# A change to a kernel

A Trainium2 kernel in raw Bass. Each change is traced through the code before it is run; then its result is given, and at the end why.

## The inputs

From the reference program:

~~~python
kernel_name = 'mk_seq_postln_d1_jaxref_r8_e00cc0'
~~~

The reference program's inputs, by name, type and shape:

~~~text
L0_attn_hidden_states: float32 [16, 256, 128]
L0_attn_in_w_cls: float32 [384, 128]
L0_attn_in_b_cls: float32 [384]
L0_attn_out_w_cls: float32 [128, 128]
L0_attn_out_b_cls: float32 [128]
L0_attn_in_w_loc: float32 [384, 128]
L0_attn_in_b_loc: float32 [384]
L0_attn_out_w_loc: float32 [128, 128]
L0_attn_out_b_loc: float32 [128]
L0_ffn_gate_w: float32 [64, 128]
L0_ffn_gate_bias: float32 [64]
L0_ffn_We_gate: float32 [64, 128, 64]
L0_ffn_We_up: float32 [64, 128, 64]
L0_ffn_We_down: float32 [64, 64, 128]
L0_ffn_Ws_gate: float32 [128, 64]
L0_ffn_Ws_up: float32 [128, 64]
L0_ffn_Ws_down: float32 [64, 128]
~~~

## The kernel

This version passes the check below. Parts that the changes do not touch are left out, as marked.

~~~python
import numpy as np
import concourse.bass as bass
from concourse import mybir
from contextlib import ExitStack
P = 128
BATCH, SEQ, E = 16, 256, 128
HEADS, DH, WIN = 16, 8, 16
NG, GH = 4, 4
TOK = BATCH * SEQ
NT = SEQ // P
QT = P - 2 * WIN
QN = [QT, QT, SEQ - 2 * QT]
NW = len(QN)
XW = QT * (NW - 1) + P
EXP, F, TOPK, NGRP, TOPG = 64, 64, 8, 8, 4
GS = EXP // NGRP
NPAIR = EXP // 2 + 1
QUARTERS = 4
QTOK = TOK // QUARTERS
SUB = 512
NSUB = QTOK // SUB
NEG = -1e30
EPS = 1e-5
ROUTE_SCALE = 2.5
SM_SCALE = 1.0 / float(np.sqrt(DH))
C_ID = 0
C_MQ = C_ID + P
C_MT = C_MQ + NW * P
C_SELM = C_MT + NW * QT
C_HEAD = C_SELM + NG * P
C_J = C_HEAD + HEADS
C_TOK = C_J + EXP + 2
C_C = C_TOK + NT * P
C_N = C_C + 3
B_QK, B_V, B_O, B_N = 0, 8 * P, 9 * P, 10 * P
W_QK = 0
W_V = W_QK + 8 * P
W_O, W_OC, W_QC, W_KC, W_VC = (W_V + P * n for n in range(1, 6))
W_G = W_VC + P
W_BQC, W_BKC, W_BVC = W_G + EXP, W_G + EXP + 1, W_G + EXP + 2
W_N = W_BVC + 1
def build(nc, x, wsmall, brows, gbias, wexp, consts, out):
    f32, f32r, bf16 = mybir.dt.float32, mybir.dt.float32r, mybir.dt.bfloat16
    ALU, ACT, AX = mybir.AluOpType, mybir.ActivationFunctionType, mybir.AxisListType
    ctx = ExitStack()
    with ctx:
        def sb(name, shape, dt=f32):
            return ctx.enter_context(nc.sbuf_tensor(name, shape, dt))
        def sem(name):
            return ctx.enter_context(nc.semaphore(name))
        def hold(eng):
            eng.sem_inc(holds, 1)
        cst = sb("cst", [P, C_N])
        wts = sb("wts", [P, W_N])
        x1_all = sb("x1_all", [P, TOK // P, E])
        x1Th = sb("x1Th", [P, TOK], f32r)
        x1Tl = sb("x1Tl", [P, TOK], f32r)
        wT_all = sb("wT_all", [P, TOK], f32r)
        ident_b = sb("ident_b", [P, P], bf16)
        maskq_b = sb("maskq_b", [P, NW, P], bf16)
        maskt_b = sb("maskt_b", [P, NW, QT], bf16)
        selm_b = sb("selm_b", [P, NG, P], bf16)
        tok_r = sb("tok_r", [4, NT, P], f32r)
        brow = sb("brow", [4, B_N])
        brow_h = sb("brow_h", [4, B_N], f32r)
        brow_r = sb("brow_r", [4, B_N], f32r)
        ones_r = sb("ones_r", [2, SEQ], f32r)
        gb = sb("gb", [P, EXP])
        neg_half = sb("neg_half", [P, 4])
        ident = cst[:, C_ID:C_ID + P]
        head_mask = cst[:, C_HEAD:C_HEAD + HEADS]
        jsel = cst[:, C_J:C_J + EXP + 2]
        c_q, c_k, c_b = (cst[:, C_C + n:C_C + n + 1] for n in range(3))
        xin = sb("xin", [P, 2, NT, E])
        xres = sb("xres", [P, NT, E])
        xT = sb("xT", [P, 2, XW])
        hi4 = sb("hi4", [P, 2 * SEQ], f32r)
        QB = sb("QB", [P, 2, NG, SEQ], f32r)
        KP = sb("KP", [P, 2, NG, XW], f32r)
        V = sb("V", [P, 2, NW, HEADS, 32])
        negm = sb("negm", [P, GH, NG])
        negmb = sb("negmb", [P, GH, 32], bf16)
        negmT = sb("negmT", [P, QT], bf16)
        Pe = sb("Pe", [P, GH, NG, QT])
        cu = sb("cu", [P, NG * QT])
        rec = sb("rec", [P, NG, GH])
        ctxn = sb("ctxn", [P, NG, GH, DH])
        ctxT = sb("ctxT", [P, SEQ])
        cq = sb("cq", [P, 1])
        qblk = sb("qblk", [P, HEADS])
        cqt = sb("cqt", [P, HEADS])
        cmax = sb("cmax", [HEADS, 2])
        ca = sb("ca", [HEADS, SEQ])
        csum = sb("csum", [HEADS, 2])
        cat = sb("cat", [P, NT, HEADS])
        cxb = sb("cxb", [P, HEADS])
        cmm = sb("cmm", [P, HEADS])
        cctx = sb("cctx", [P, 1])
        cpad = sb("cpad", [P, P])
        rr = sb("rr", [P, NT, E])
        st6 = sb("st6", [P, NT, 6])
        mv = sb("mv", [P, NT, 2])
        veps = sb("veps", [P, NT])
        rstd = sb("rstd", [P, NT])
        x1t = sb("x1t", [P, NT, E])
        x1Tf = sb("x1Tf", [P, SEQ])
        th = sb("th", [P, NT, EXP])
        sg = sb("sg", [P, NT, EXP])
        sc = sb("sc", [P, NT, EXP])
        g8 = sb("g8", [P, NT, NGRP, 8])
        gs = sb("gs", [P, NT, NGRP])
        grank = sb("grank", [P, NT, NGRP])
        gtop = sb("gtop", [P, NT, 8])
        gleft = sb("gleft", [P, NT, NGRP])
# ... lines 115 to 128 left out
        SG, SU, H = (V[:].rearrange("p i w h c -> p (i w h c)")[:, NSUB * SUB * n:NSUB * SUB * (n + 1)]
# ... lines 130 to 132 left out
        YT = sb("YT", [P, NSUB, SUB])
# ... lines 134 to 140 left out
        bank = [ctx.enter_context(nc.psum_tensor(f"bank{n}", [P, 512], f32)) for n in range(8)]
        bkF, bkB = bank[0], bank[1]
        S_bk, ST_bk = bank[2:4], bank[4:6]
        bkT, bkC = bank[6], bank[7]
        bkTb = bkT[:].bitcast(bf16)
# ... lines 146 to 151 left out
        cu_s, cr_s = sem("cu_s"), sem("cr_s")
        s_ps, smax, m_ps, m_sb = sem("s_ps"), sem("smax"), sem("m_ps"), sem("m_sb")
        st_ps, expd, pv_ps, cn, cT_ps = sem("st_ps"), sem("expd"), sem("pv_ps"), sem("cn"), sem("cT_ps")
        b_ps = sem("b_ps")
        wr_s, poolq = sem("wr_s"), sem("poolq")
        clsP, clsA, clsV = sem("clsP"), sem("clsA"), sem("clsV")
        mb_s, backq = sem("mb_s"), sem("backq")
        o_ps, dveq, var_s, pw_s, x1_s = sem("o_ps"), sem("dveq"), sem("var_s"), sem("pw_s"), sem("x1_s")
        x1T_ps, x1T_sb, g_ps, th_s, wc_s, w_ps, wT_s = (sem(n) for n in (
            "x1T_ps", "x1T_sb", "g_ps", "th_s", "wc_s", "w_ps", "wT_s"))
# ... lines 162 to 170 left out
        NQ = 4
        NS = NW * GH
        TRIOS = NPAIR // 3
        ATQ, BKQ = 10, 17
# ... lines 175 to 181 left out
            def load_x(b, u):
                sp.dma_start(xin[:, u], xv[b]).then_inc(ld_x, 16)
            def load_residual(b):
                sp.wait_ge(xfree, b + 1)
                hold(sp)
                sp.dma_start(xres[:], xv[b]).then_inc(ld_r, 16)
# ... lines 188 to 198 left out
            def load(j, n, pair):
                sp.wait_ge(wl_s, n)
                hold(sp)
                sp.wait_ge(ld_w, 16 * n)
                hold(sp)
                sp.dma_start(wraw[:, (j + 1) % 3], wexp[pair]).then_inc(ld_w, 16)
            ov = out.rearrange("(q t p) e -> q p t e", t=SUB // P, p=P)
            sp.dma_start(wraw[:, 0], wexp[0]).then_inc(ld_w, 16)
            def store(q, s):
                i = NSUB * q + s - NSUB
                sp.wait_ge(yo_s, i + 1)
                hold(sp)
                sp.wait_ge(st_o, 16 * i + 32)
                hold(sp)
                sp.dma_start(ov[i], yo[:, s]).then_inc(st_o, 16)
            def load_trio(q, k, stores):
                for j in range(3):
                    load(j, q * NPAIR + 3 * k + j + 1, 3 * k + j + 1)
                    if stores and j < NSUB:
                        store(q, j)
# ... lines 219 to 229 left out
        def _(pool):
# ... lines 231 to 233 left out
            pool.memset(V[:], 0.0).then_inc(pool_c, 1)
            pool.memset(negmb[:], 0.0).then_inc(pool_c, 1)
            pool.memset(gtop[:], 3e38).then_inc(pool_c, 1)
            pool.memset(ctxT[:], 0.0).then_inc(pool_c, 1)
# ... lines 238 to 263 left out
            def low_part(j, n, pair):
                pool.wait_ge(wh_s, n + 1)
                if pair is not None:
                    hold(pool)
                    pool.tensor_copy(wsel[:, j], jsel[:, bass.ds(2 * pair, 2)].unsqueeze(2)
                                     .broadcast_to((P, 2, F))).then_inc(wsel_s, 1)
                pool.tensor_tensor(wl[:, j], wraw[:, j], wh[:, j].bitcast(f32), ALU.subtract).then_inc(wl_s, 1)
            def low_hidden(j, s, n):
                pool.wait_ge(hh_s, NSUB * n + s + 1)
                pool.tensor_tensor(hl[:, j, s], H[:, s], hh[:, j, s].bitcast(f32),
                                   ALU.subtract).then_inc(hl_s, 1)
# ... lines 275 to 277 left out
            def trio(q, k, tail):
                for j in range(3):
                    n = q * NPAIR + 3 * k + j
                    low_part((j + 1) % 3, n + 1, 3 * k + j)
                    for s in range(NSUB):
                        low_hidden(j, s, n)
                        if tail and j > 0 and s == 0:
                            inverse_out(q, j - 1)
            def inverse_out(q, s):
                pool.wait_ge(yvar, NSUB * q + s - NSUB + 1)
                pool.tensor_tensor(yrs[:], yve[:], neg_half[:], ALU.pow).then_inc(ypw, 1)
# ... lines 289 to 293 left out
                    trio(q, k, False)
            for s in range(NSUB):
                inverse_out(QUARTERS, s)
        @block.scalar
        def _(act):
            act.wait_ge(ld_c, 64)
            act.activation(ident_b[:], ident, ACT.Copy).then_inc(cst_ok, 1)
            act.activation(maskq_b[:].rearrange("p w k -> p (w k)"), cst[:, C_MQ:C_MQ + NW * P], ACT.Copy).then_inc(cst_ok, 1)
            act.activation(maskt_b[:].rearrange("p w k -> p (w k)"), cst[:, C_MT:C_MT + NW * QT], ACT.Copy).then_inc(cst_ok, 1)
            act.activation(selm_b[:].rearrange("p w k -> p (w k)"), cst[:, C_SELM:C_SELM + NG * P], ACT.Copy).then_inc(cst_ok, 1)
            act.activation(tok_r[:].rearrange("p w k -> p (w k)"), cst[0:4, C_TOK:C_TOK + NT * P], ACT.Copy).then_inc(cst_ok, 1)
            act.activation(brow_h[:], brow[:], ACT.Copy).then_inc(cst_ok, 1)
            act.preload_act_table(ACT.Exp)
            act.sem_inc(expd, 2)
            act.sem_inc(cu_s, 1)
            act.sem_inc(cr_s, 1)
            act.sem_inc(th_s, 1)
            act.sem_inc(wT_s, 1)
            act.sem_inc(v_sb, 1)
            def x_rows(b, u):
                act.wait_ge(xT_ps, b + 1)
                act.activation(xT[:, u, WIN:WIN + SEQ], bkF[:, 0:SEQ], ACT.Copy).then_inc(xT_sb, 1)
            def high(b, k):
                act.wait_ge(qk_ps, NQ * b + k + 1)
                act.activation(hi4[:], bkF[:], ACT.Copy).then_inc(qk_hi, 1)
            def values(b, u):
                act.wait_ge(v_ps, b + 1)
                act.activation(V[:, u, :, :, 0:DH],
                               bkF[:, 0:NW * P].rearrange("p (w h d) -> p w h d", w=NW, h=HEADS),
                               ACT.Copy).then_inc(v_sb, 1)
            def max_row(b, t):
                act.wait_ge(m_ps, NW * b + t + 1)
                act.activation(negmT[:, 0:QN[t]], bkTb[:, 0:QN[t]], ACT.Copy).then_inc(m_sb, 1)
            def exps(b, t):
                for r in range(GH):
                    act.wait_ge(st_ps, NS * b + GH * t + r + 1)
                    act.activation(Pe[:, r, :, 0:QN[t]],
                                   ST_bk[r % 2][:, 0:NG * QN[t]].rearrange("p (g q) -> p g q", g=NG),
                                   ACT.Exp, scale=SM_SCALE).then_inc(expd, 1)
            def context(b, t):
                act.wait_ge(pv_ps, NW * b + t + 1)
                act.activation(cu[:, 0:NG * QN[t]], bkC[:, 0:NG * QN[t]], ACT.Copy).then_inc(cu_s, 1)
            def ctx_rows(b, t):
                act.wait_ge(cT_ps, NW * b + t + 1)
                lo = 1 if t == 0 else 0
                act.activation(ctxT[:, QT * t + lo:QT * t + QN[t]], bkT[:, lo:QN[t]],
                               ACT.Copy).then_inc(cr_s, 1)
            def x1_rows(b):
                act.wait_ge(x1T_ps, b + 1)
                act.activation(x1Tf[:], bkB[:, 0:SEQ], ACT.Copy).then_inc(x1T_sb, 1)
                act.activation(x1Th[:, bass.ds(SEQ * b, SEQ)], bkB[:, 0:SEQ], ACT.Copy).then_inc(x1T_sb, 1)
            def gate_tanh(b):
                act.wait_ge(g_ps, b + 1)
                act.activation(th[:].rearrange("p j e -> p (j e)"), bkB[:, 0:NT * EXP], ACT.Tanh,
                               scale=0.5).then_inc(th_s, 1)
            def route_rows(b):
                act.wait_ge(w_ps, b + 1)
                act.activation(wT_all[:, bass.ds(SEQ * b, SEQ)], bkB[:, 0:SEQ], ACT.Copy).then_inc(wT_s, 1)
            def batch(b, u, back, front):
                max_row(b, 0)
                if front:
                    x_rows(b + 1, 1 - u)
                exps(b, 0)
                max_row(b, 1)
                if back:
                    x1_rows(b - 1)
                if front:
                    high(b + 1, 0)
                if back:
                    gate_tanh(b - 1)
                act.wait_ge(clsP, 6 * b + 1)
                act.activation(cq[:], bkB[:, 0:1], ACT.Identity, bias=wts[:, W_BQC:W_BQC + 1]).then_inc(clsA, 1)
                context(b, 0)
                exps(b, 1)
                act.wait_ge(clsV, 7 * b + 3)
                act.activation(ca[:], bkB[0:HEADS, 0:SEQ], ACT.Exp, bias=cmax[:, 1:2], scale=SM_SCALE,
                               accum_out=csum[:, 0:1]).then_inc(clsA, 1)
                if front:
                    high(b + 1, 1)
                context(b, 1)
                ctx_rows(b, 0)
                max_row(b, 2)
                if front:
                    high(b + 1, 2)
                exps(b, 2)
                ctx_rows(b, 1)
                if front:
                    high(b + 1, 3)
                context(b, 2)
                if front:
                    values(b + 1, 1 - u)
                ctx_rows(b, 2)
                if back:
                    route_rows(b - 1)
            x_rows(0, 0)
            for k in range(NQ):
                high(0, k)
            values(0, 0)
            batch(0, 0, False, True)
            with act.Fori(0, BATCH // 2 - 1) as i:
                batch(2 * i + 1, 1, True, True)
                batch(2 * i + 2, 0, True, True)
            batch(BATCH - 1, 1, True, False)
            x1_rows(BATCH - 1)
            gate_tanh(BATCH - 1)
            route_rows(BATCH - 1)
            act.preload_act_table(ACT.Silu)
            act.sem_inc(sg_s, 2)
            act.sem_inc(yT_s, 2)
            def high_part(j, n):
                act.wait_ge(ld_w, 16 * n + 16)
                act.wait_ge(y_ps, NSUB * n + 1)
                act.activation(wh[:, j], wraw[:, j], ACT.Copy).then_inc(wh_s, 1)
            def hidden(s, n):
                act.wait_ge(g_ps2, NSUB * n + s + 1)
                act.wait_ge(su_s, NSUB * n + s + 1)
                act.activation(SG[:, s], G_bk[s][:], ACT.Silu).then_inc(sg_s, 1)
            def high_hidden(j, s, n):
                act.wait_ge(h_s, NSUB * n + s + 3)
                act.activation(hh[:, j, s], H[:, s], ACT.Copy).then_inc(hh_s, 1)
            high_part(0, 0)
            def out_rows(q, s):
                act.wait_ge(y_ps, NSUB * q * NPAIR + s + 4)
                act.activation(YT[:, s], Y_bk[s][:], ACT.Copy).then_inc(yT_s, 1)
            def trio(q, k, tail):
                for j in range(3):
                    n = q * NPAIR + 3 * k + j
                    hidden(0, n)
                    high_part((j + 1) % 3, n + 1)
                    if tail and j == 0:
                        out_rows(q, 0)
                    hidden(1, n)
                    if tail and j == 0:
                        out_rows(q, 1)
                    high_hidden(j, 0, n)
                    high_hidden(j, 1, n)
            with act.Fori(0, TRIOS) as k:
                trio(0, k, False)
            with act.Fori(1, QUARTERS) as q:
                trio(q, 0, True)
                with act.Fori(1, TRIOS) as k:
                    trio(q, k, False)
            for s in range(NSUB):
                out_rows(QUARTERS, s)
        @block.vector
        def _(dve):
            links = {}
            def link(ins, base, chain):
                links[chain] += 1
                ins.then_inc(chain, 1)
                dve.wait_ge(chain, base + links[chain])
            dve.wait_ge(cst_ok, 6)
            dve.scalar_tensor_tensor(brow_r[:], brow_h[:].bitcast(f32), c_b[0:4], brow[:],
                                     ALU.mult, ALU.add).then_inc(cst_ok, 1)
            dve.wait_ge(pool_c, 10)
            dve.sem_inc(smax, 2)
            dve.sem_inc(cn, 1)
            dve.sem_inc(xfree, 1)
            def rows_of(b, k, u):
                dve.wait_ge(qk_hi, NQ * b + k + 1)
                g = 2 * (k % 2)
                dst, c = (QB[:, u, g:g + 2, :], c_q) if k < 2 else (KP[:, u, g:g + 2, WIN:WIN + SEQ], c_k)
                dve.scalar_tensor_tensor(dst, hi4[:].bitcast(f32).rearrange("p (a s) -> p a s", a=2), c,
                                         bkF[:].rearrange("p (a s) -> p a s", a=2),
                                         ALU.mult, ALU.add).then_inc(qk_sb, 1)
            def maxima(b, t):
                n = QN[t]
                for r in range(GH):
                    dve.wait_ge(s_ps, NS * b + GH * t + r + 1)
                    dve.tensor_reduce(negm[0:n, r], S_bk[r % 2][0:n, :].rearrange("p (g k) -> p g k", g=NG),
                                      AX.X, ALU.max, negate=True).then_inc(smax, 1)
                dve.wait_ge(smax, NS * b + GH * (t + 1) + 2)
                link(dve.tensor_copy(negmb[0:n, :, 0:NG], negm[0:n]), ATQ * b, dveq)
                dve.tensor_tensor(negmb[0:n, :, NG:2 * NG], negm[0:n], negmb[0:n, :, 0:NG],
                                  ALU.subtract).then_inc(mb_s, 1)
            def normalise(b, t):
                n = QN[t]
                cv = bkT[0:n, :].rearrange("p (g r c) -> p g r c", g=NG, r=GH)
                dve.wait_ge(b_ps, NW * b + t + 1)
                link(dve.reciprocal(rec[0:n], cv[:, :, :, DH]), ATQ * b, dveq)
                dve.tensor_tensor(ctxn[0:n], cv[:, :, :, 0:DH],
                                  rec[0:n].unsqueeze(3).broadcast_to((n, NG, GH, DH)), ALU.mult).then_inc(cn, 1)
            def residual(b):
                base = BKQ * b
                dve.wait_ge(o_ps, b + 1)
                dve.wait_ge(ld_r, 16 * b + 16)
                dve.tensor_tensor(rr[:].rearrange("p j e -> p (j e)"), bkB[:, 0:NT * E],
                                  xres[:].rearrange("p j e -> p (j e)"), ALU.add).then_inc(xfree, 1)
                dve.wait_ge(xfree, b + 2)
                for j in range(NT):
                    last = dve.bn_stats(st6[:, j], rr[:, j])
                link(last, base, backq)
                hold(dve)
                for j in range(NT):
                    last = dve.bn_aggr(mv[:, j], st6[:, j])
                link(last, base, backq)
                dve.tensor_scalar(veps[:], mv[:, :, 1], EPS, None, ALU.add).then_inc(var_s, 1)
            def norm1(b):
                dve.wait_ge(pw_s, b + 1)
                dve.wait_ge(x1c_s, b + 1)
                for j in range(NT):
                    last = dve.tensor_scalar(x1t[:, j], rr[:, j], mv[:, j, 0:1], rstd[:, j:j + 1],
                                             ALU.subtract, ALU.mult)
                last.then_inc(x1_s, 1)
            def group_sums(b):
                base = BKQ * b
                dve.wait_ge(th_s, b + 2)
                link(dve.tensor_scalar(sg[:], th[:], 0.5, 0.5, ALU.mult, ALU.add), base, backq)
                link(dve.tensor_tensor(sc[:], sg[:], gb[:].unsqueeze(1).broadcast_to((P, NT, EXP)), ALU.add), base, backq)
                hold(dve)
                for j in range(NT):
                    for a in range(NGRP):
                        last = dve.max(g8[:, j, a], sc[:, j, GS * a:GS * (a + 1)])
                link(last, base, backq)
                link(dve.tensor_tensor(gs[:], g8[:, :, :, 0], g8[:, :, :, 1], ALU.add), base, backq)
            def keep_groups(b):
                base = BKQ * b
                hold(dve)
                for j in range(NT):
                    last = dve.max(grank[:, j], gs[:, j])
                link(last, base, backq)
                link(dve.tensor_copy(gtop[:, :, 0:TOPG], grank[:, :, 0:TOPG]), base, backq)
                hold(dve)
                for j in range(NT):
                    last = dve.match_replace(gleft[:, j], gtop[:, j], gs[:, j], -3e38)
                link(last, base, backq)
                link(dve.tensor_tensor(gout[:], gleft[:], gs[:], ALU.is_equal), base, backq)
                link(dve.scalar_tensor_tensor(msk[:].rearrange("p j (a s) -> p j a s", a=NGRP),
                                              gout[:].unsqueeze(3).broadcast_to((P, NT, NGRP, GS)), NEG,
                                              sc[:].rearrange("p j (a s) -> p j a s", a=NGRP),
                                              ALU.mult, ALU.add), base, backq)
            def top_experts(b):
                base = BKQ * b
                hold(dve)
                for j in range(NT):
                    last = dve.max(top[:, j], msk[:, j])
                link(last, base, backq)
                hold(dve)
                for j in range(NT):
                    last = dve.match_replace(rep[:, j], top[:, j], msk[:, j], -3e38)
                link(last, base, backq)
                link(dve.tensor_tensor(sel[:], rep[:], msk[:], ALU.not_equal), base, backq)
                link(dve.tensor_tensor(wun[:], sg[:], sel[:], ALU.mult), base, backq)
            def inverse_sums(b):
                base = BKQ * b
                link(dve.reduce_sum(wsum[:], wun[:], AX.X), base, backq)
                link(dve.tensor_scalar(wsum[:], wsum[:], 1e-20, None, ALU.add), base, backq)
                dve.reciprocal(wrec[:], wsum[:]).then_inc(wr_s, 1)
            def cls_max(b):
                dve.wait_ge(clsP, 6 * b + 3)
                link(dve.tensor_reduce(cmax[:, 0:1], bkB[0:HEADS, 0:SEQ], AX.X, ALU.max, negate=True), ATQ * b, dveq)
                dve.tensor_scalar(cmax[:, 1:2], cmax[:, 0:1], SM_SCALE, None, ALU.mult).then_inc(clsV, 1)
            def cls_probs(b):
                dve.wait_ge(clsA, 2 * b + 2)
                link(dve.reciprocal(csum[:, 1:2], csum[:, 0:1]), ATQ * b, dveq)
                dve.tensor_scalar(ca[:], ca[:], csum[:, 1:2], None, ALU.mult).then_inc(clsV, 1)
            def cls_ctx(b):
                dve.wait_ge(clsP, 6 * b + 6)
                link(dve.tensor_tensor(cmm[:], bkB[:, 0:HEADS], head_mask, ALU.mult), ATQ * b, dveq)
                link(dve.reduce_sum(cctx[:], cmm[:], AX.X), ATQ * b, dveq)
                dve.tensor_tensor(cpad[:, 0:1], cctx[:], wts[:, W_BVC:W_BVC + 1], ALU.add).then_inc(clsV, 1)
            def cls_copy(b, k, dst, cols):
                dve.wait_ge(clsP, 6 * b + k)
                dve.tensor_copy(dst, bkB[:, 0:cols]).then_inc(clsV, 1)
            def batch(b, u, back, front):
                links[dveq] = links[backq] = 0
                maxima(b, 0)
                maxima(b, 1)
                if back:
                    residual(b - 1)
                    norm1(b - 1)
                if front:
                    rows_of(b + 1, 0, 1 - u)
                maxima(b, 2)
                dve.wait_ge(clsA, 2 * b + 1)
                dve.tensor_scalar(qblk[:], head_mask, cq[:, 0:1], None, ALU.mult).then_inc(clsV, 1)
                if back:
                    group_sums(b - 1)
                cls_copy(b, 2, cqt[:], HEADS)
                normalise(b, 0)
                cls_max(b)
                if front:
                    rows_of(b + 1, 1, 1 - u)
                cls_probs(b)
                if back:
                    keep_groups(b - 1)
                cls_copy(b, 4, cat[:].rearrange("p j h -> p (j h)"), NT * HEADS)
                if front:
                    rows_of(b + 1, 2, 1 - u)
                cls_copy(b, 5, cxb[:], HEADS)
                normalise(b, 1)
                if back:
                    top_experts(b - 1)
                    inverse_sums(b - 1)
                cls_ctx(b)
                if front:
                    rows_of(b + 1, 3, 1 - u)
                normalise(b, 2)
                assert links[dveq] == ATQ and links[backq] in (0, BKQ), links
            for k in range(NQ):
                rows_of(0, k, 0)
            batch(0, 0, False, True)
            with dve.Fori(0, BATCH // 2 - 1) as i:
                batch(2 * i + 1, 1, True, True)
                batch(2 * i + 2, 0, True, True)
            batch(BATCH - 1, 1, True, False)
            links[backq] = 0
            for part in (residual, norm1, group_sums, keep_groups, top_experts, inverse_sums):
                part(BATCH - 1)
            dve.wait_ge(x1c_s, BATCH + 1)
            dve.sem_inc(su_s, 2)
            dve.sem_inc(h_s, 2)
            dve.sem_inc(yrr, 2)
            dve.sem_inc(st_o, 32)
            def hidden(s, n, routed):
                c = NSUB * n + s
                dve.wait_ge(sg_s, c + 3)
                dve.wait_ge(u_ps, c + 1)
                dve.tensor_tensor(SU[:, s], SG[:, s], U_bk[s][:], ALU.mult).then_inc(su_s, 1)
                dve.wait_ge(su_s, c + 3)
                dve.wait_ge(hl_s, c + 1)
                if routed is None:
                    dve.tensor_copy(H[:, s], SU[:, s]).then_inc(h_s, 1)
                else:
                    dve.wait_ge(w_b, routed + s + 1)
                    dve.tensor_tensor(H[:, s], SU[:, s], W_bk[s][:], ALU.mult).then_inc(h_s, 1)
            YL = 2
            def add_x1(q, s):
                i = NSUB * q + s - NSUB
                dve.wait_ge(yt_ps, i + 1)
                dve.tensor_tensor(yr[:, s], W_bk[s][:].rearrange("p (t e) -> p t e", e=E),
                                  x1_all[:, bass.ds((SUB // P) * i, SUB // P), :], ALU.add).then_inc(yrr, 1)
            def statistics(q, s):
                i = NSUB * q + s - NSUB
                links[yq] = 0
                dve.wait_ge(yrr, i + 3)
                for t in range(SUB // P):
                    last = dve.bn_stats(yst[:, t], yr[:, s, t])
                link(last, YL * i, yq)
                hold(dve)
                for t in range(SUB // P):
                    last = dve.bn_aggr(ymv[:, t], yst[:, t])
                link(last, YL * i, yq)
                dve.tensor_scalar(yve[:], ymv[:, :, 1], EPS, None, ALU.add).then_inc(yvar, 1)
            def finish(q, s):
                i = NSUB * q + s - NSUB
                dve.wait_ge(ypw, i + 1)
                dve.wait_ge(st_o, 16 * i + 16)
                for t in range(SUB // P):
                    last = dve.tensor_scalar(yo[:, s, t], yr[:, s, t], ymv[:, t, 0:1], yrs[:, t:t + 1],
                                             ALU.subtract, ALU.mult)
                last.then_inc(yo_s, 1)
                dve.wait_ge(yo_s, i + 1)
                hold(dve)
# ... lines 648 to 668 left out
            for s in range(NSUB):
                statistics(QUARTERS, s)
                finish(QUARTERS, s)
        @block.tensor
        def _(pe):
            def mm(o, a, b_, first, last):
                return pe.matmul(o, a, b_, start=first, stop=last)
            pe.wait_ge(cst_ok, 7)
            pe.wait_ge(pool_c, 10)
            def x_rows(b, u):
                pe.wait_ge(ld_x, 16 * b + 16)
                pe.wait_ge(v_sb, b + 1)
                for j in range(NT):
                    last = pe.transpose(bkF[:, P * j:P * (j + 1)], xin[:, u, j], ident)
                last.then_inc(xT_ps, 1)
            def project(b, u, k):
                if k == 0:
                    pe.wait_ge(xT_sb, b + 1)
                else:
                    pe.wait_ge(qk_sb, NQ * b + k)
                for m in range(2):
                    blk = 2 * k + m
                    o = bkF[:, SEQ * m:SEQ * (m + 1)]
                    mm(o, brow_r[0:2, B_QK + P * blk:B_QK + P * (blk + 1)], ones_r[:], True, False)
                    last = mm(o, wts[:, W_QK + P * blk:W_QK + P * (blk + 1)], xT[:, u, WIN:WIN + SEQ], False, True)
                last.then_inc(qk_ps, 1)
            def values(b, u):
                pe.wait_ge(qk_sb, NQ * b + NQ)
                for t in range(NW):
                    o = bkF[:, P * t:P * (t + 1)]
                    mm(o, ones_r[:, 0:P], brow_r[0:2, B_V:B_V + P], True, False)
                    last = mm(o, xT[:, u, QT * t:QT * t + P], wts[:, W_V:W_V + P], False, True)
                last.then_inc(v_ps, 1)
            def scores(b, u, t):
                n = QN[t]
                for r in range(GH):
                    i = NS * b + GH * t + r
                    pe.wait_ge(smax, i + 1)
                    hold(pe)
                    o = S_bk[r % 2]
                    mm(o[0:n, :].rearrange("p (g k) -> p g k", g=NG), ident_b[0:n, 0:n],
                       maskq_b[0:n, t].unsqueeze(1).broadcast_to((n, NG, P)), True, False)
                    for g in range(NG):
                        last = mm(o[0:n, P * g:P * (g + 1)], QB[32 * r:32 * r + 32, u, g, QT * t:QT * t + n],
                                  KP[32 * r:32 * r + 32, u, g, QT * t:QT * t + P], False, g == NG - 1)
                    last.then_inc(s_ps, 1)
            def max_rows(b, t):
                n = QN[t]
                pe.wait_ge(mb_s, NW * b + t + 1)
                if t != 1:
                    pe.wait_ge(cr_s, NW * b + (1 if t == 0 else 2))
                hold(pe)
                pe.transpose(bkTb[:, 0:n], negmb[0:n].rearrange("p r c -> p (r c)"),
                             ident_b[0:n, 0:n]).then_inc(m_ps, 1)
            def scores_t(b, u, t):
                n = QN[t]
                pe.wait_ge(m_sb, NW * b + t + 1)
                for r in range(GH):
                    pe.wait_ge(expd, NS * b + GH * t + r + 1)
                    o = ST_bk[r % 2]
                    rows = slice(32 * r, 32 * r + 32)
                    mm(o[:, 0:NG * n].rearrange("p (g q) -> p g q", g=NG), ident_b[:],
                       maskt_b[:, t, 0:n].unsqueeze(1).broadcast_to((P, NG, n)), True, False)
                    for g in range(NG):
                        mm(o[:, n * g:n * (g + 1)], selm_b[rows, g], negmT[rows, 0:n], False, False)
                        last = mm(o[:, n * g:n * (g + 1)], KP[rows, u, g, QT * t:QT * t + P],
                                  QB[rows, u, g, QT * t:QT * t + n], False, g == NG - 1)
                    last.then_inc(st_ps, 1)
            def pv(b, u, t):
                n = QN[t]
                pe.wait_ge(cu_s, NW * b + t + 1)
                pe.wait_ge(v_sb, b + 2)
                for r in range(GH):
                    pe.wait_ge(expd, NS * b + GH * t + r + 3)
                    for g in range(NG):
                        last = mm(bkC[32 * r:32 * r + 32, n * g:n * (g + 1)],
                                  V[:, u, t, NG * g + r], Pe[:, r, g, 0:n], True, True)
                last.then_inc(pv_ps, 1)
            def by_queries(b, t):
                n = QN[t]
                pe.wait_ge(cu_s, NW * b + t + 2)
                if t < NW - 1:
                    pe.wait_ge(m_sb, NW * b + t + 2)
                else:
                    pe.wait_ge(cr_s, NW * b + t + 1)
                if n < QT:
                    hold(pe)
                for g in range(NG):
                    last = pe.transpose(bkT[0:n, P * g:P * (g + 1)], cu[:, n * g:n * (g + 1)], ident)
                last.then_inc(b_ps, 1)
            def ctx_t(b, t):
                n = QN[t]
                pe.wait_ge(cn, NW * b + t + 2)
                hold(pe)
                pe.transpose(bkT[:, 0:n], ctxn[0:n].rearrange("p g r d -> p (g r d)"),
                             ident[0:n, 0:n]).then_inc(cT_ps, 1)
            def out_proj(b):
                pe.wait_ge(cr_s, NW * (b + 1) + 1)
                pe.wait_ge(clsV, 7 * b + 7)
                pe.wait_ge(wT_s, b + 1)
                for j in range(NT):
                    o = bkB[:, P * j:P * (j + 1)]
                    mm(o, tok_r[:, j], brow_r[:, B_O:B_O + P], True, False)
                    if j == 0:
                        mm(o, cpad[:], wts[:, W_OC:W_OC + P], False, False)
                    last = mm(o, ctxT[:, P * j:P * (j + 1)], wts[:, W_O:W_O + P], False, True)
                last.then_inc(o_ps, 1)
            def x1_rows(b):
                pe.wait_ge(x1_s, b + 1)
                for j in range(NT):
                    last = pe.transpose(bkB[:, P * j:P * (j + 1)], x1t[:, j], ident)
                last.then_inc(x1T_ps, 1)
            def gate(b):
                pe.wait_ge(x1T_sb, 2 * b + 2)
                for j in range(NT):
                    last = mm(bkB[:, EXP * j:EXP * (j + 1)], x1Tf[:, P * j:P * (j + 1)],
                              wts[:, W_G:W_G + EXP], True, True)
                last.then_inc(g_ps, 1)
            def route_rows(b, cls):
                pe.wait_ge(wc_s, b + 1)
                if cls:
                    pe.wait_ge(clsV, 7 * b + 14)
                for j in range(NT):
                    last = pe.transpose(bkB[:, P * j:P * (j + 1)],
                                        wcat[:, j].bitcast(f32).rearrange("p a e -> p (a e)"), ident)
                last.then_inc(w_ps, 1)
            def cls_q(b, u):
                pe.wait_ge(th_s, b + 1)
                mm(bkB[:, 0:1], wts[:, W_QC:W_QC + P], xT[:, u, WIN:WIN + 1], True, True).then_inc(clsP, 1)
            def cls_qk(b):
                pe.wait_ge(clsV, 7 * b + 1)
                mm(bkB[:, 0:HEADS], wts[:, W_KC:W_KC + P], qblk[:], True, True).then_inc(clsP, 1)
            def cls_scores(b, u):
                pe.wait_ge(clsV, 7 * b + 2)
                mm(bkB[0:HEADS, 0:SEQ], cqt[:], xT[:, u, WIN:WIN + SEQ], True, False)
                mm(bkB[0:HEADS, 0:SEQ], qblk[:], wts[:, W_BKC:W_BKC + 1].broadcast_to((P, SEQ)),
                   False, True).then_inc(clsP, 1)
            def cls_t(b):
                pe.wait_ge(clsV, 7 * b + 4)
                hold(pe)
                for j in range(NT):
                    last = pe.transpose(bkB[:, HEADS * j:HEADS * (j + 1)], ca[:, P * j:P * (j + 1)],
                                        ident[0:HEADS, 0:HEADS])
                last.then_inc(clsP, 1)
            def cls_mean(b, u):
                pe.wait_ge(clsV, 7 * b + 5)
                for j in range(NT):
                    last = mm(bkB[:, 0:HEADS], xin[:, u, j], cat[:, j], j == 0, j == NT - 1)
                last.then_inc(clsP, 1)
            def cls_ctx(b):
                pe.wait_ge(clsV, 7 * b + 6)
                mm(bkB[:, 0:HEADS], wts[:, W_VC:W_VC + P], cxb[:], True, True).then_inc(clsP, 1)
            def batch(b, u, back, front):
                if back:
                    out_proj(b - 1)
                max_rows(b, 0)
                scores(b, u, 1)
                if front:
                    x_rows(b + 1, 1 - u)
                scores_t(b, u, 0)
                max_rows(b, 1)
                if back:
                    x1_rows(b - 1)
                if front:
                    project(b + 1, 1 - u, 0)
                if back:
                    gate(b - 1)
                scores(b, u, 2)
                cls_q(b, u)
                pv(b, u, 0)
                cls_qk(b)
                scores_t(b, u, 1)
                by_queries(b, 0)
                cls_scores(b, u)
                if front:
                    project(b + 1, 1 - u, 1)
                pv(b, u, 1)
                ctx_t(b, 0)
                cls_t(b)
                if front:
                    project(b + 1, 1 - u, 2)
                max_rows(b, 2)
                cls_mean(b, u)
                by_queries(b, 1)
                scores_t(b, u, 2)
                ctx_t(b, 1)
                cls_ctx(b)
                if front:
                    project(b + 1, 1 - u, 3)
                pv(b, u, 2)
                if front:
                    values(b + 1, 1 - u)
                by_queries(b, 2)
                if front:
                    scores(b + 1, 1 - u, 0)
                ctx_t(b, 2)
                if back:
                    route_rows(b - 1, True)
            x_rows(0, 0)
            for k in range(NQ):
                project(0, 0, k)
            values(0, 0)
            scores(0, 0, 0)
            batch(0, 0, False, True)
            with pe.Fori(0, BATCH // 2 - 1) as i:
                batch(2 * i + 1, 1, True, True)
                batch(2 * i + 2, 0, True, True)
            batch(BATCH - 1, 1, True, False)
            out_proj(BATCH - 1)
            x1_rows(BATCH - 1)
            gate(BATCH - 1)
            route_rows(BATCH - 1, False)
            pe.wait_ge(wT_s, BATCH + 1)
            pe.wait_ge(x1l_s, BATCH)
            pe.wait_ge(smax, NS * BATCH + 2)
            pe.wait_ge(cn, NW * BATCH + 1)
            pe.sem_inc(y_ps, 5)
            def gate_up(j, s, q, n):
                c = NSUB * n + s
                xs = bass.ds(QTOK * q + SUB * s, SUB)
                pe.wait_ge(sg_s, c + 1)
                if s == 0:
                    pe.wait_ge(wl_s, n + 3)
                mm(G_bk[s][:], wh[:, j, 0], x1Th[:, xs], True, False)
                mm(G_bk[s][:], wh[:, j, 0], x1Tl[:, xs], False, False)
                mm(G_bk[s][:], wl[:, j, 0], x1Th[:, xs], False, True).then_inc(g_ps2, 1)
                pe.wait_ge(su_s, c + 1)
                mm(U_bk[s][:], wh[:, j, 1], x1Th[:, xs], True, False)
                mm(U_bk[s][:], wh[:, j, 1], x1Tl[:, xs], False, False)
                mm(U_bk[s][:], wl[:, j, 1], x1Th[:, xs], False, True).then_inc(u_ps, 1)
            def shares(j, s, q, n, tail):
                pe.wait_ge(h_s, NSUB * n + s + 1)
                if s == 0:
                    pe.wait_ge(wsel_s, n)
                if tail:
                    pe.wait_ge(yrr, NSUB * q + s + 1)
                mm(W_bk[s][:], wsel[:, j].rearrange("p a f -> p (a f)"),
                   wT_all[:, bass.ds(QTOK * q + SUB * s, SUB)], True, True).then_inc(w_b, 1)
            def down(j, s, q, n, first, last):
                c = NSUB * n + s
                if first:
                    pe.wait_ge(yT_s, NSUB * q + s + 1)
                pe.wait_ge(hh_s, c + 1)
                mm(Y_bk[s][:], wh[:, j, 2], hh[:, j, s], first, False)
                mm(Y_bk[s][:], wl[:, j, 2], hh[:, j, s], False, False)
                pe.wait_ge(hl_s, c + 3)
                mm(Y_bk[s][:], wh[:, j, 2], hl[:, j, s], False, last).then_inc(y_ps, 1)
            def by_tokens(q, s):
                pe.wait_ge(yT_s, NSUB * q + s + 1)
                pe.wait_ge(h_s, NSUB * NPAIR * q + s + 1)
                for t in range(SUB // P):
                    last = pe.transpose(W_bk[s][:, P * t:P * (t + 1)], YT[:, s, P * t:P * (t + 1)], ident)
                last.then_inc(yt_ps, 1)
# ... lines 922 to 950 left out
def layouts(a):
    def f(n):
        return np.ascontiguousarray(np.asarray(a[n]))
    e = E
    wl_, bl = f("L0_attn_in_w_loc"), f("L0_attn_in_b_loc")
# ... lines 956 to 958 left out
    for part in range(2):
        for g in range(NG):
            for r in range(GH):
                h = NG * g + r
                rows = slice(part * e + DH * h, part * e + DH * (h + 1))
# ... lines 964 to 983 left out
    we[1:NPAIR, :, 2] = f("L0_ffn_We_down").reshape(EXP // 2, P, P)
    return {"x": f("L0_attn_hidden_states").reshape(TOK, E), "wsmall": ws, "brows": br,
            "gbias": f("L0_ffn_gate_bias"), "wexp": we, "consts": constants()}
def constants():
    c = np.zeros((P, C_N), np.float32)
    c[:, C_ID:C_ID + P] = np.eye(P)
    i, j = np.arange(QT)[:, None], np.arange(P)[None]
    for t in range(NW):
        key = QT * t - WIN + j
        ok = (j - i >= 0) & (j - i <= 2 * WIN) & (key >= 1) & (key < SEQ)
        m = np.where(ok, 0.0, NEG)
        c[0:QT, C_MQ + P * t:C_MQ + P * (t + 1)] = m
        c[:, C_MT + QT * t:C_MT + QT * (t + 1)] = m.T
    for r in range(GH):
        for g in range(NG):
            c[32 * r + g, C_SELM + P * g:C_SELM + P * (g + 1)] = 1
# ... lines 1000 to 1008 left out
    c[:4, C_C + 2] = [0, -1, 0, -1]
    return c
def kernel(**inputs):
    import concourse.bacc as _bacc
    from concourse.bass_utils import run_bass_kernel_spmd as _run
    nc = _bacc.Bacc("TRN2", target_bir_lowering=False, num_devices=1)
    arrays = layouts(inputs)
    args = [nc.dram_tensor(f"in_{n}", a.shape, mybir.dt.float32, kind="ExternalInput").ap()
            for n, a in arrays.items()]
    args.append(nc.dram_tensor("out_0", (TOK, E), mybir.dt.float32, kind="ExternalOutput").ap())
    build(nc, *args)
    r = _run(nc, [{f"in_{n}": a for n, a in arrays.items()}], core_ids=[0])
    return r.results[0]["out_0"].reshape(BATCH, SEQ, E)
~~~

## The check

Each version is built for the chip and then run in the instruction-level simulator with its race detector on. The run must end, and the outputs must be finite and agree with the reference within bounds. A version can fail by a data race, a semaphore race, a deadlock, NaN or inf, wrong values, a read of memory that it has not written, or a refusal by the build. The simulator fills memory that was never written with NaN and refuses most reads of bytes that still belong to an earlier tile.

## Change 1, to the kernel above

~~~diff
--- before.py
+++ after.py
@@ -324,8 +324,8 @@
             def max_row(b, t):
                 act.wait_ge(m_ps, NW * b + t + 1)
                 act.activation(negmT[:, 0:QN[t]], bkTb[:, 0:QN[t]], ACT.Copy).then_inc(m_sb, 1)
-            def exps(b, t):
-                for r in range(GH):
+            def exps(b, t, groups=range(GH)):
+                for r in groups:
                     act.wait_ge(st_ps, NS * b + GH * t + r + 1)
                     act.activation(Pe[:, r, :, 0:QN[t]],
                                    ST_bk[r % 2][:, 0:NG * QN[t]].rearrange("p (g q) -> p g q", g=NG),
@@ -375,13 +375,14 @@
                 max_row(b, 2)
                 if front:
                     high(b + 1, 2)
-                exps(b, 2)
+                exps(b, 2, range(0, 2))
+                if front:
+                    high(b + 1, 3)
+                exps(b, 2, range(2, GH))
                 ctx_rows(b, 1)
                 if front:
-                    high(b + 1, 3)
+                    values(b + 1, 1 - u)
                 context(b, 2)
-                if front:
-                    values(b + 1, 1 - u)
                 ctx_rows(b, 2)
                 if back:
                     route_rows(b - 1)
@@ -456,12 +457,14 @@
                 dve.scalar_tensor_tensor(dst, hi4[:].bitcast(f32).rearrange("p (a s) -> p a s", a=2), c,
                                          bkF[:].rearrange("p (a s) -> p a s", a=2),
                                          ALU.mult, ALU.add).then_inc(qk_sb, 1)
-            def maxima(b, t):
+            def maxima(b, t, groups=range(GH)):
                 n = QN[t]
-                for r in range(GH):
+                for r in groups:
                     dve.wait_ge(s_ps, NS * b + GH * t + r + 1)
                     dve.tensor_reduce(negm[0:n, r], S_bk[r % 2][0:n, :].rearrange("p (g k) -> p g k", g=NG),
                                       AX.X, ALU.max, negate=True).then_inc(smax, 1)
+                if groups[-1] < GH - 1:
+                    return
                 dve.wait_ge(smax, NS * b + GH * (t + 1) + 2)
                 link(dve.tensor_copy(negmb[0:n, :, 0:NG], negm[0:n]), ATQ * b, dveq)
                 dve.tensor_tensor(negmb[0:n, :, NG:2 * NG], negm[0:n], negmb[0:n, :, 0:NG],
@@ -557,7 +560,7 @@
                 dve.tensor_copy(dst, bkB[:, 0:cols]).then_inc(clsV, 1)
             def batch(b, u, back, front):
                 links[dveq] = links[backq] = 0
-                maxima(b, 0)
+                maxima(b, 0, range(2, GH))
                 maxima(b, 1)
                 if back:
                     residual(b - 1)
@@ -584,14 +587,18 @@
                 normalise(b, 1)
                 if back:
                     top_experts(b - 1)
+                if front:
+                    rows_of(b + 1, 3, 1 - u)
+                if back:
                     inverse_sums(b - 1)
                 cls_ctx(b)
                 if front:
-                    rows_of(b + 1, 3, 1 - u)
+                    maxima(b + 1, 0, range(0, 2))
                 normalise(b, 2)
                 assert links[dveq] == ATQ and links[backq] in (0, BKQ), links
             for k in range(NQ):
                 rows_of(0, k, 0)
+            maxima(0, 0, range(0, 2))
             batch(0, 0, False, True)
             with dve.Fori(0, BATCH // 2 - 1) as i:
                 batch(2 * i + 1, 1, True, True)
@@ -699,9 +706,9 @@
                     mm(o, ones_r[:, 0:P], brow_r[0:2, B_V:B_V + P], True, False)
                     last = mm(o, xT[:, u, QT * t:QT * t + P], wts[:, W_V:W_V + P], False, True)
                 last.then_inc(v_ps, 1)
-            def scores(b, u, t):
+            def scores(b, u, t, groups=range(GH)):
                 n = QN[t]
-                for r in range(GH):
+                for r in groups:
                     i = NS * b + GH * t + r
                     pe.wait_ge(smax, i + 1)
                     hold(pe)
@@ -720,10 +727,11 @@
                 hold(pe)
                 pe.transpose(bkTb[:, 0:n], negmb[0:n].rearrange("p r c -> p (r c)"),
                              ident_b[0:n, 0:n]).then_inc(m_ps, 1)
-            def scores_t(b, u, t):
+            def scores_t(b, u, t, groups=range(GH)):
                 n = QN[t]
-                pe.wait_ge(m_sb, NW * b + t + 1)
-                for r in range(GH):
+                if groups[0] == 0:
+                    pe.wait_ge(m_sb, NW * b + t + 1)
+                for r in groups:
                     pe.wait_ge(expd, NS * b + GH * t + r + 1)
                     o = ST_bk[r % 2]
                     rows = slice(32 * r, 32 * r + 32)
@@ -819,10 +827,11 @@
                 pe.wait_ge(clsV, 7 * b + 6)
                 mm(bkB[:, 0:HEADS], wts[:, W_VC:W_VC + P], cxb[:], True, True).then_inc(clsP, 1)
             def batch(b, u, back, front):
+                scores(b, u, 1, range(0, 2))
                 if back:
                     out_proj(b - 1)
                 max_rows(b, 0)
-                scores(b, u, 1)
+                scores(b, u, 1, range(2, GH))
                 if front:
                     x_rows(b + 1, 1 - u)
                 scores_t(b, u, 0)
@@ -850,17 +859,20 @@
                 max_rows(b, 2)
                 cls_mean(b, u)
                 by_queries(b, 1)
-                scores_t(b, u, 2)
+                scores_t(b, u, 2, range(0, 2))
+                if front:
+                    project(b + 1, 1 - u, 3)
+                scores_t(b, u, 2, range(2, GH))
                 ctx_t(b, 1)
                 cls_ctx(b)
                 if front:
-                    project(b + 1, 1 - u, 3)
+                    values(b + 1, 1 - u)
                 pv(b, u, 2)
                 if front:
-                    values(b + 1, 1 - u)
+                    scores(b + 1, 1 - u, 0, range(0, 2))
                 by_queries(b, 2)
                 if front:
-                    scores(b + 1, 1 - u, 0)
+                    scores(b + 1, 1 - u, 0, range(2, GH))
                 ctx_t(b, 2)
                 if back:
                     route_rows(b - 1, True)
~~~

### Trace

**Step 1. Hunks in diff order.**
- ACT `exps`: gains `groups` (st_ps, expd, Pe, banks 4/5).
- ACT `batch`: `exps(b, 2)` is split around `high(b + 1, 3)` (bkF, hi4, qk_hi), and `values(b + 1)` (bkF, V, v_sb) moves ahead of `context(b, 2)`.
- DVE `maxima`: gains `groups` and an early return (s_ps, smax, negm, negmb, dveq, mb_s, banks 2/3).
- DVE `batch`: `maxima(b, 0)` keeps groups 2,3. `rows_of(b+1, 3)` moves ahead of `inverse_sums`. `maxima(b+1, 0)` groups 0,1 go before `normalise(b, 2)`, with a prologue call for batch 0.
- PE `scores` and `scores_t`: gain `groups`, and the m_sb wait is kept only if `groups[0] == 0`.
- PE `batch`: `scores(b, 1)` is split around `out_proj` and `max_rows(b, 0)`; `scores_t(b, 2)` around `project(b+1, 3)`; `values(b+1)` goes before `pv(b, 2)`; `scores(b+1, 0)` is split around `by_queries(b, 2)`.

**Step 2. Is every score group reduced once and in order?** Prologue: `maxima(0,0,range(0,2))`, then batch 0 does groups 2,3, t=1, t=2, and groups 0,1 of batch 1. A middle batch 7 starts with groups 2,3 (indices 86, 87), since batch 6 did 84, 85. Batch 15 has front False and ends at index 191. PE issues the same order: `scores(0,0,0)` is the full prologue call, and later batches issue 0,1 then 2,3. The wait `s_ps >= NS*b + GH*t + r + 1` matches the index each time.

**Step 3. Early return and link counts.** `groups[-1]` is 1 for range(0,2), so it returns with no link; it is 3 for range(2,4), so it continues. Links on dveq per batch: 3 maxima, 3 normalise, 1 `cls_max`, 1 `cls_probs`, 2 `cls_ctx` = 10 = ATQ. The partial call adds none, and the assert holds. Before the negmb copy, `smax >= 12b + 6` counts the 2 seeds plus all reductions through 12b+3, including the two made in the previous batch. Their negm bytes are therefore complete.

**Step 4. Can scores overwrite a bank still being reduced?** `scores` at index i waits `smax >= i+1`; with seed 2 this means reduction i-2, the last user of bank i%2, is done. For b=1, t=0, r=0: i=12, smax 13, reduction 10 (batch 0, t=2, r=2) complete. For r=2: smax 15 needs reduction 12, one of the moved ones. For `scores(1,1,0)`: i=16, smax 17 needs reduction 14, at the start of DVE batch 1. Each split call still has its wait and hold, so banks 2 and 3 are ordered.

**Step 5. Is negmb rewritten before `max_rows` reads it?** Previously all of `scores(b,1)` followed `max_rows(b,0)`; now groups 0,1 precede it. `maxima(b,1)` writes negmb only after its r=3 reduction, which waits for `scores(b,1,3)`. That matmul follows `max_rows(b,0)` on PE, and the Trainium skill (tensor engine page) states that matmuls complete in program order. The early groups touch only negm, which PE never reads. `maxima(b+1,0)` writes negmb after `scores(b+1,0,3)`, long after `max_rows(b,2)`. The negm reads of `maxima(b,2)` precede the moved reductions on the DVE queue by many waited instructions. Closed.

**Step 6. The bkF and hi4 chain.** PE order stays x_rows, project 0..3, values. `project(b+1,3)` waits `qk_sb >= 4(b+1)+3`, so `rows_of(b+1,2)` has finished with bkF and hi4. `high(b+1,3)` waits qk_ps, and `rows_of(b+1,3)` waits qk_hi. `values` on PE waits `qk_sb >= 4(b+1)+4`, ACT waits v_ps, and the next `x_rows` waits `v_sb >= b+3`. No two users overlap. KP and QB half 1-u were last read in batch b-1, before the projections on PE.

**Step 7. V written earlier.** `values(b+1, 1-u)` writes V half 1-u while `pv(b,2)` reads half u. Half 1-u was last read by `pv(b-1,2)`, before this values matmul. The count v_sb may reach b+3 early, but `pv(b)` asks b+2, meaning its own values are done, which remains true. `scores(b+1,0,·)` follows PE `values`, so all four rows_of results are present.

**Step 8. scores_t without the m_sb wait.** Groups 2,3 follow groups 0,1 on the same queue, and that first call waited `m_sb >= 3b+3`; negmT is rewritten only by `max_row(b+1,0)`, whose m_ps comes after. For r=2, `expd >= 12b+11` means exp index 12b+8 is done. Between the halves only bkF is written, so accumulation in banks 4/5 is untouched. Pe slices: `exps(b,2,r)` follows `pv(b,1)` through st_ps, and `pv(b,2)` waits up to `expd >= 12b+14`, all twelve.

**Step 9. Is there a cycle late in batch b?** Walk:
- PE `scores_t(2,{0,1})` needs `exps(b,1)`, done; ACT `exps {0,1}` follows.
- PE `project 3` needs `rows_of 2`. DVE gets that from ACT `high 2`, ahead of the exps. Then ACT `high 3`, PE `scores_t {2,3}`, ACT `exps {2,3}`.
- DVE: cxb copy after `cls_mean`, `normalise(b,1)` after `by_queries(b,1)`, both earlier on PE; `top_experts`, `rows_of 3` after `high 3`, `inverse_sums`.
- PE `ctx_t 1` needs normalise 1, ahead of `rows_of 3`. ACT `ctx_rows 1` follows. PE `cls_ctx` needs clsV 7b+6. DVE `cls_ctx` follows.
- PE `values` needs `rows_of 3`; ACT `values` follows; PE `pv 2`; ACT `context 2`.
- PE `scores(b+1,0,{0,1})` needs reductions up to 12b+11, done; DVE reduces them.
- PE `by_queries 2` needs cu_s 3b+4 (`context 2`) and cr_s 3b+3 (`ctx_rows 1`), both available.
- PE `scores(b+1,0,{2,3})` needs the two moved reductions, which DVE issues before `normalise(b,2)`. Then `ctx_t 2` gets cn 3b+4 and ACT `ctx_rows 2` runs.

No wait points backwards.

**Step 10. Batch start.** Does `scores(b,1,{0,1})` before `out_proj(b-1)` block? It needs reductions 12b+2 and 12b+3, whose scores are already issued and which follow `normalise(b-1,2)` on DVE. Then `out_proj` needs cr_s 3b+1, clsV 7b and wT_s b, all from batch b-1. `maxima(b,1)` r=2 waits for scores issued after `out_proj` and `max_rows(b,0)`; `max_rows` needs mb_s 3b+1, produced before `maxima(b,1)`. `residual` follows `out_proj`. Clear.

**Step 11. bkT, bkB, cu and the unseen Pool and SP lines.** `by_queries 2` still waits cr_s and cu_s, so bkT and cu keep their order. `route_rows(b-1)` still waits clsV 7b+7 before touching bkB. The Pool batch body and the xin load waits are left out; in the printed lines `cls_mean`, the last xin reader, still precedes project 3 and values, and the order of `wr_s` increments is unchanged. `rows_of 3` waits on nothing from Pool, so delaying wr_s closes no loop in the printed code.

**Step 12. Legality.** No operand, shape or memory is new; range slices are Python-time, and `b + 1` in the loops is already used by `rows_of`. No semaphore gains an incrementing engine.

**Step 13. Weighing.** No fault was met. The riskiest change is `scores(b,1)` groups 0,1 passing ahead of `max_rows(b,0)`; negmb stays safe through the `s_ps` wait of r=3 in `maxima(b,1)`. The next is the moved reductions before `normalise(b,2)`, which the PE order supports. What remains uncertain is the left-out Pool and SP waits. The forecast is a pass.

Verdict before the run: it passes the check (chance of passing: 91 in 100).

### Result

The version failed with a data race.

~~~text
RaceCondition: Single-core race (core 0)
WRITE(negm) without proper synchronization with prior op READ(negm) which is DVE instruction #11, but this WRITE is only synchronized with DVE instructions through #10.
Prior Instruction I-1392 : DVE TensorTensor wait:S[dveq]>=1 out=[dt.bfloat16@negmb_set+4:[[128, 96], [32, 4], [1, 4]]] in=[dt.float32@negm_set:[[16, 96], [1, 16]], dt.bfloat16@negmb_set:[[128, 96], [32, 4], [1, 4]]] op=AluOpType.subtract  update:S[mb_s]++1
Current Instruction I-1394 : DVE TensorReduce wait:S[s_ps]>=5 out=[dt.float32@negm_set:[[16, 96], [1, 4]]] in=[dt.float32@bank2_set:[[512, 96], [128, 4], [1, 128]]] op=AluOpType.max axis=AxisListType.X negate=True  update:S[smax]++1
~~~

## Trying a fix

The message names `negm`: I-1394, the first `tensor_reduce` of `maxima(0, 1)` (waiting `s_ps` at 5), writes it while I-1392, the subtract of `maxima(0, 0)` that increments `mb_s`, may still read it. DVE is ordered with its own instructions only through #10, and the subtract is #11. Formerly `scores(b, u, 1)` came after `max_rows(b, 0)`, which waits for `mb_s`, so `s_ps` at 5 implied that the subtract was done. The line `scores(b, u, 1, range(0, 2))` ahead of `out_proj` removed that path. The repair can order the t=1 reductions after the t=0 subtract. A DVE wait for `mb_s` at `NW * b + 1` does so and keeps the early scores. For t=2 and the next t=0, `max_rows` still precedes the scores, so neither needs a wait.

~~~diff
--- before.py
+++ after.py
@@ -460,4 +460,6 @@
             def maxima(b, t, groups=range(GH)):
                 n = QN[t]
+                if t == 1:
+                    dve.wait_ge(mb_s, NW * b + 1)
                 for r in groups:
                     dve.wait_ge(s_ps, NS * b + GH * t + r + 1)
~~~

`mb_s` has no seed and gains one per `maxima`, so `NW * b + 1` counts exactly the t=0 subtract of batch b. It is already issued on DVE when the wait comes, so no cycle can arise, and the next increment follows the wait. The first `negmb` overwrite is ordered too. The other split calls keep their PE and ACT orderings. What remains is a second race hidden by the first, perhaps in the left-out Pool or SP waits. Chance of passing: 88 in 100.

The patched version passed the check.

The run confirms that the `mb_s` wait closes the reported race and that no other shows in the simulator; the patched version was not run on a chip. It cures the fault by restoring the lost order for t=1 alone. It gives up any overlap of the t=0 subtract with the first t=1 reduction, while the early scores stay. Two halves of `negm`, chosen by `t % 2`, would be another place to mend.

## Why change 1 failed

The rule that decides the case comes from the message: DVE queue order alone does not order a write after an earlier read by the same engine. The writer needs an explicit drain, or a semaphore path from the completion of the reader or of a later DVE compute instruction. Before the change, the wait in `max_rows(b, 0)`, ahead of the t=1 scores, gave that path.

The Trainium skill's Vector page measures stale same-engine reads after writes, which is a different hazard, so harm on a chip stays unclear here.

The trace in hindsight. Step 5 went wrong in its conclusion, "Closed.", which it drew for the early groups from "The early groups touch only negm, which PE never reads." That PE never reads `negm` is true, but it does not protect a reader on DVE. The step looked for a reader on PE and followed `negmb`, although the subtract `dve.tensor_tensor(negmb[0:n, :, NG:2 * NG], negm[0:n], ...)` reads `negm` on DVE.

The printed code showed the gap. The subtract carries only `then_inc(mb_s, 1)`, and `max_rows` is its waiter, now behind the two early scores. Step 3 showed that reductions complete before the copy, not that the readers finish before the next rewrite.

For `maxima(b+1, 0)`, `max_rows(b, 2)` waits for `mb_s` before `scores(b+1, 0)`, so the patched version needs no wait there. Step 13 said that no fault was met, which is false. It named the right move as riskiest, but closed it for `negmb` alone.

To carry over. When PE work is moved ahead of a wait in another engine's chain, list every buffer that this wait protected on the producing engine too. For each rewrite on DVE, find an explicit drain in between, or a semaphore path from the completion of the last DVE read, or of a DVE compute instruction after it, since this checker does not accept queue order alone.
